# A change to a kernel

A Trainium2 kernel in Tile. Each change is traced through the code before it is run; then its result is given, and at the end why.

## The inputs

From the reference program:

~~~python
kernel_name = 'mk_rec_standalone_d1_rec_9f20fc'
def setup_inputs(seed: int = 0):
    np.random.seed(seed)
    _w = jnp.asarray
    def _rec_inputs():
        import jax
        import jax.numpy as jnp
        _rk = jax.random.key(seed)
        r_sparse_embedding = -9.29491e-06 + 0.100016 * jax.random.normal(jax.random.fold_in(_rk, 1), (1024, 39, 64), jnp.float32)
        return r_sparse_embedding
    r_sparse_embedding = _rec_inputs()
    def _L0_rec_setup():
        import jax, jax.numpy as jnp
        import numpy as np
        B, F, E = (2048, 39, 64)
        HID = [64, 64, 64]
        def _cin_layer(Xk, X0, W, b):
            O = W.shape[0]
            Hk, Fdim = (Xk.shape[1], X0.shape[1])
            Wr = W.reshape(O, Hk, Fdim)
            return jnp.einsum('bhe,bfe,ohf->boe', Xk, X0, Wr) + b[None, :, None]
        key = jax.random.key(seed)
        ks = jax.random.split(key, 10)
        x = jax.random.normal(ks[0], (B, F, E), dtype=jnp.float32) * 0.1
        in0, in12 = (F * F, F * HID[0])
        W0 = jax.random.normal(ks[1], (HID[0], in0), dtype=jnp.float32) * 0.02
        b0 = jnp.zeros((HID[0],), dtype=jnp.float32)
        W1 = jax.random.normal(ks[2], (HID[1], in12), dtype=jnp.float32) * 0.02
        b1 = jnp.zeros((HID[1],), dtype=jnp.float32)
        W2 = jax.random.normal(ks[3], (HID[2], in12), dtype=jnp.float32) * 0.02
        b2 = jnp.zeros((HID[2],), dtype=jnp.float32)
        fc_w = jax.random.normal(ks[4], (1, sum(HID)), dtype=jnp.float32) * 0.05
        fc_b = jnp.zeros((1,), dtype=jnp.float32)
        return {'sparse_embedding': x, 'W0': W0, 'b0': b0, 'W1': W1, 'b1': b1, 'W2': W2, 'b2': b2, 'fc_w': fc_w, 'fc_b': fc_b}
    _L0_rec_all = _L0_rec_setup()
    _L0_rec_in = {k: v for k, v in _L0_rec_all.items() if k in ('W0', 'b0', 'W1', 'b1', 'W2', 'b2', 'fc_w', 'fc_b', )}
    del _L0_rec_all
    return {
        "r_sparse_embedding": r_sparse_embedding,
        "L0_rec_W0": _L0_rec_in["W0"],
        "L0_rec_b0": _L0_rec_in["b0"],
        "L0_rec_W1": _L0_rec_in["W1"],
        "L0_rec_b1": _L0_rec_in["b1"],
        "L0_rec_W2": _L0_rec_in["W2"],
        "L0_rec_b2": _L0_rec_in["b2"],
        "L0_rec_fc_w": _L0_rec_in["fc_w"],
        "L0_rec_fc_b": _L0_rec_in["fc_b"],
    }
~~~

## The kernel

This version passes the check below.

~~~python
from contextlib import ExitStack
import concourse.bass as bass
import concourse.tile as tile
from concourse import mybir
from concourse._compat import with_exitstack
F32 = mybir.dt.float32
I32 = mybir.dt.int32
AF = mybir.ActivationFunctionType
ALU = mybir.AluOpType
AX = mybir.AxisListType
B, F, E, H = 1024, 39, 64, 64
FH = F * H
FT = F + 1
NG = 3
K = NG * F
NX = 128 - K
NT = 5
STEP = (0, 2, 2, 3, 1)
BASE = (0, 35, 11, 1, 17)
OFFSET = (0, 1, 3, 2, -1)
ONLY = 9
PAIRS = ((0, 1), (0, 2), (3, 1), (3, 2), (0, 4), (3, 4))
NPAIR = len(PAIRS)
SQUARE = 32
NCHUNK = NPAIR + 2
MM = 512
SUB = 1024
BLK = 2048
NA = 10
NQ = NA // 2
NW = 3
NF = F // NW
BB = BLK // E
SB = SUB // E
NBLK = B // BB
NTAB = 3
NY = 3
YB = B // 4
U_STEPS = ((10, -29), (20, -8), (23, -2), (25, -36), (28, 32))
V_STEPS = ((0, -3), (20, 6), (25, 33), (28, -35), (31, -39))
def label(i, row):
    if row < K:
        return (row % F + BASE[i] + STEP[i] * (row // F)) % F
    e = row - K
    if i == NT - 1 and e < ONLY:
        return F
    return 3 * e + (e >= ONLY) + (e > ONLY) + OFFSET[i]
def small_labels(r):
    u = 4 + r + 2 * min(r, 23) + sum(by for at, by in U_STEPS if r >= at)
    return u, u + sum(by for at, by in V_STEPS if r >= at)
def split(labels, taken):
    rows = []
    for row, ab in enumerate(labels):
        key = tuple(sorted(ab))
        if key not in taken:
            taken.add(key)
            rows.append((row, *ab))
    runs = []
    while rows:
        n = 1
        if len(rows) > 1:
            by = [y - x for x, y in zip(rows[0], rows[1])]
            kind = (rows[0][1] == rows[0][2], rows[0][2] == F)
            while (
                n < len(rows)
                and by[0] == 1
                and by[1] > 0
                and by[2] == (0 if kind[1] else by[1])
                and [y - x for x, y in zip(rows[n - 1], rows[n])] == by
                and (rows[n][1] == rows[n][2], rows[n][2] == F) == kind
            ):
                n += 1
        row, p, q = rows[0]
        runs.append((row, n, p, q, by[1] if n > 1 else 1, by[2] if n > 1 else 1))
        rows = rows[n:]
    return runs
_taken = set()
RUNS = [
    split([(label(i, row), label(k, row)) for row in range(128)], _taken) for i, k in PAIRS
]
RUNS.append(split([small_labels(r) for r in range(SQUARE)], _taken))
RUNS.append(split([(small_labels(r)[0], F) for r in range(SQUARE)], _taken))
assert _taken == {(a, b) for a in range(F) for b in range(a, FT)}
assert max(2 * s + b for s, b in zip(STEP, BASE)) <= F
@with_exitstack
def cin_kernel(ctx: ExitStack, tc: tile.TileContext, x, w0t, b0, w1, b1, w2, b2, fc_w, fc_b, out):
    nc = tc.nc
    PSUM = bass.MemoryType.PSUM
    DRAM = bass.MemoryType.DRAM
    const = ctx.enter_context(tc.tile_pool(name="const", bufs=1))
    dram = ctx.enter_context(tc.tile_pool(name="dram", bufs=1, space=DRAM))
    prods = ctx.enter_context(tc.tile_pool(name="prods", bufs=4))
    psum = ctx.enter_context(tc.tile_pool(name="psum", bufs=8, space=PSUM))
    ctx.enter_context(tc.manual_schedule())
    xv = x.rearrange("b f e -> f b e")
    xd = [dram.tile([2 * FT, BLK], F32, name=f"xd{k}") for k in range(NTAB)]
    xh = [dram.tile([F, SUB], F32, name=f"xh{k}") for k in range(2)]
    def bank(name):
        return psum.tile([128, MM], F32, name=name, tag="po")
    def load(n, engine=nc.sync):
        first = n % 2 * FT
        engine.dma_start(
            xd[n // 2 % NTAB][first : first + F].rearrange("f (b e) -> f b e", e=E),
            xv[:, n * BB : (n + 1) * BB, :],
        )
    def gather_rows(dst, table, k):
        nc.gpsimd.indirect_dma_start(
            dst, None, table, bass.IndirectOffsetOnAxis(ap=lists[:, k : k + 1], axis=0)
        )
    def roll(n, tiles=range(NT)):
        for i in tiles:
            k = n % 2 * NT + i
            gather_rows(rt[n % 2][:, i], xd[n // 2 % NTAB][: FT if k < NT else 2 * FT], k)
    def roll_small(n):
        table = xd[n // 2 % NTAB].rearrange("f (t c) -> (f t) c", c=SUB)
        for k, dst in enumerate((ut, vt)):
            gather_rows(dst[n // 2 % 2], table, 2 * NT + k)
    wa = const.tile([128, NCHUNK, 3 * H], F32, name="wa")
    columns = const.tile([128, 3], F32, name="columns")
    v2 = const.tile([128, 128], F32, name="v2")
    v2v = v2.rearrange("p (low s b) -> p low s b", s=2, b=32)
    twice = const.tile([128, H, 2], F32, name="twice")
    b2s = const.tile([H, 1], F32, name="b2s")
    b1s = const.tile([128, 1], F32, name="b1s")
    b0s = const.tile([128, 1], F32, name="b0s")
    fc0s = columns[:, 1:2]
    fcb = const.tile([NY * 32, 1], F32, name="fcb")
    wfin = const.tile([H + F, 1], F32, name="wfin")
    kfin = const.tile([NY * 32, 1], F32, name="kfin")
    lists = const.tile([128, 2 * NT + 2], I32, name="lists")
    rt = [const.tile([128, NT, BLK], F32, name=f"r{k}") for k in range(2)]
    ut = [const.tile([128, SUB], F32, name=f"u{k}") for k in range(2)]
    vt = [const.tile([128, SUB], F32, name=f"v{k}") for k in range(2)]
    ones = const.tile([16, 2, 128], F32, name="ones")
    ones1 = const.tile([16, 2, 128], F32, name="ones1")
    both = const.tile([128, F * FT], F32, name="both")
    pairs = const.tile([128, NCHUNK, 128], F32, name="pairs")
    unit = const.tile([128, 128], F32, name="unit")
    def product(n, c, cols=slice(0, BLK), p=None):
        if p is None:
            p = prods.tile([128, BLK], F32, name="p", tag="p")
        if c < NPAIR:
            i, k = PAIRS[c]
            r = rt[n % 2]
            nc.vector.tensor_tensor(p[:, cols], r[:, i, cols], r[:, k, cols], ALU.mult)
        else:
            nc.vector.tensor_tensor(p[:, 0:SUB], ut[n // 2 % 2], vt[n // 2 % 2], ALU.mult)
        return p
    prep = tc.tile_pool(name="prep", bufs=1)
    with prep as prep:
        w2s = prep.tile([128, FH // 2], F32, name="w2s")
        w1s = prep.tile([128, FH // 2], F32, name="w1s")
        w0s = prep.tile([NW * F, NF * H], F32, name="w0s")
        flat = prep.tile([128, 4, NA, 32], F32, name="flat")
        fcrow = prep.tile([1, 3 * H], F32, name="fcrow")
        fcrow2 = prep.tile([1, 2, H, 2], F32, name="fcrow2")
        fc2 = prep.tile([128, H], F32, name="fc2")
        warm = prep.tile([1, 1], F32, name="warm")
        place = prep.tile([128, 1], I32, name="place")
        apart = prep.tile([128, 128], I32, name="apart")
        shifts = prep.tile([128, 3, NT], F32, name="shifts")
        steps_at = prep.tile([128, 2, 5], F32, name="steps_at")
        steps_by = prep.tile([128, 2, 5], F32, name="steps_by")
        lane = prep.tile([128, 1], I32, name="lane")
        parity = prep.tile([128, 2], I32, name="parity")
        mask = prep.tile([128, 2], F32, name="mask")
        nc.vector.memset(ones, 1.0)
        nc.vector.memset(fc2, 0.0)
        nc.vector.memset(v2, 0.0)
        nc.vector.memset(warm, 0.0)
        nc.vector.memset(wfin[0:H], 1.0)
        nc.sync.dma_start(fcrow, fc_w)
        def load_half(k):
            nc.scalar.dma_start(
                xh[k].rearrange("f (b e) -> b f e", e=E), x[k * SB : (k + 1) * SB]
            )
        nc.scalar.dma_start(w2s, w2.rearrange("o (s n) -> (o s) n", s=2))
        load_half(0)
        nc.scalar.dma_start(w0s, w0t.rearrange("b (s a) h -> (b s) (a h)", s=NW))
        nc.scalar.dma_start(w1s, w1.rearrange("o (s n) -> (o s) n", s=2))
        load_half(1)
        nc.gpsimd.iota(place, pattern=[[0, 1]], base=0, channel_multiplier=1)
        nc.gpsimd.iota(apart, pattern=[[1, 128]], base=0, channel_multiplier=-1)
        nc.scalar.copy(warm, warm)
        nc.scalar.copy(
            pairs.rearrange("p c n -> p (c n)"),
            nc.const_aps.tensor(0.0, (128, NCHUNK * 128), F32),
        )
        pv = [bank("pv") for _ in range(2)]
        pt = [bank("pt") for _ in range(2)] + pv
        idle = bank("idle")
        pw = [bank("pw") for _ in range(2)]
        small = bank("small")
        def spin(n=1, cols=MM // 2):
            for _ in range(n):
                nc.tensor.matmul(
                    idle[:, 0:cols],
                    nc.const_aps.tensor(1.0, (128, 128), F32),
                    nc.const_aps.tensor(1.0, (128, cols), F32),
                    start=True,
                    stop=True,
                )
        spin()
        tmp = prep.tile([128, 16], F32, name="tmp")
        wide = prep.tile([128, 5, NT], F32, name="wide")
        fields_of = prep.tile([128, NT], F32, name="fields_of")
        used = [0]
        def new():
            used[0] += 1
            return tmp[:, used[0] - 1 : used[0]]
        def step(x, at, by, out=None):
            out = new() if out is None else out
            nc.vector.tensor_scalar(out, x, at, by, ALU.is_ge, ALU.mult)
            return out
        def fused(out, x, scalar, y, op0, op1):
            nc.vector.scalar_tensor_tensor(out, x, scalar, y, op0, op1)
        row, j, f0, late, v, extra = (new() for _ in range(6))
        nc.vector.tensor_scalar(parity[:, 1:2], place, 1, None, ALU.bitwise_and)
        nc.gpsimd.tensor_copy(mask[:, 1:2], parity[:, 1:2])
        nc.gpsimd.tensor_scalar(mask[:, 0:1], mask[:, 1:2], -1.0, 1.0, ALU.mult, ALU.add)
        for i in range(NT):
            at = OFFSET[i] - 3 * K + (0 if i < NT - 1 else -F)
            for k, by in enumerate((STEP[i], BASE[i], at)):
                nc.gpsimd.memset(shifts[:, k, i : i + 1], float(by))
        one = ones[0:1, 0, 0:1]
        def double(dst, src):
            for s in range(2):
                nc.gpsimd.tensor_copy(dst[:, :, s], src)
        def turn(dst, row):
            nc.tensor.matmul(dst, row, one, start=True, stop=True)
        def turn_row(h, at, row, k):
            turn(small[h : h + H, at : at + 1], row[:, k * H : k * H + H])
        def turn_twice(at, row, k):
            turn(small[:, at : at + 1], row[:, k].rearrange("p h s -> p (h s)"))
        double(fcrow2[:, 1], fcrow[:, 2 * H : 3 * H])
        double(fcrow2[:, 0], fcrow[:, H : 2 * H])
        for k, series in enumerate((U_STEPS, V_STEPS)):
            for i, (at, by) in enumerate(series):
                nc.gpsimd.memset(steps_at[:, k, i : i + 1], float(at))
                nc.gpsimd.memset(steps_by[:, k, i : i + 1], float(by))
        bothv = both.rearrange("p (a b) -> p a b", b=FT)
        nc.gpsimd.memset(bothv[0:H, :, F], 0.0)
        for h in (0, H):
            turn_row(h, 1, fcrow, 0)
        for at, k in ((0, 1), (6, 0)):
            turn_twice(at, fcrow2, k)
        turn_row(0, 2, fcrow, 2)
        spin(1, MM // 4)
        nc.vector.tensor_copy(row, place)
        step(row, F, 1.0, j)
        step(row, K + ONLY, 1.0, late)
        fused(j, row, 2.0 * F, j, ALU.is_ge, ALU.add)
        fused(v, row, float(K + ONLY + 1), late, ALU.is_ge, ALU.add)
        step(row, K, 1.0, extra)
        fused(f0, j, -float(F), row, ALU.mult, ALU.add)
        fused(v, row, 3.0, v, ALU.mult, ALU.add)
        nc.vector.tensor_scalar(wide[:, 0], shifts[:, 1], f0, None, ALU.add)
        nc.vector.tensor_scalar(wide[:, 3], shifts[:, 2], v, None, ALU.add)
        fused(wide[:, 1], shifts[:, 0], j, wide[:, 0], ALU.mult, ALU.add)
        nc.vector.tensor_scalar(
            wide[:, 3, NT - 1 : NT], wide[:, 3, NT - 1 : NT], late, float(F), ALU.mult, ALU.add
        )
        nc.vector.tensor_scalar(fc2[:, 0::32], mask, small[:, 0:1], None, ALU.mult)
        step(wide[:, 1], F, -float(F), wide[:, 2])
        nc.vector.tensor_tensor(wide[:, 1], wide[:, 1], wide[:, 2], ALU.add)
        nc.vector.tensor_tensor(wide[:, 4], wide[:, 3], wide[:, 1], ALU.subtract)
        fused(fields_of, wide[:, 4], extra, wide[:, 1], ALU.mult, ALU.add)
        nc.vector.tensor_copy(lists[:, 0:NT], fields_of)
        nc.vector.tensor_scalar(lists[:, NT : 2 * NT], fields_of, float(FT), None, ALU.add)
        def fill_ones(k, engine, src):
            engine.dma_start(xd[k][F::FT].rearrange("r (p c) -> p r c", c=128), src)
        fill_ones(0, nc.gpsimd, ones)
        nc.vector.tensor_scalar(unit, apart, 0, None, ALU.is_equal)
        for h in (0, H):
            rows = slice(h, h + H)
            nc.vector.tensor_copy(
                twice[rows], unit[rows, rows].unsqueeze(2).to_broadcast([H, H, 2])
            )
        r, most, seat, far = (new() for _ in range(4))
        both_of = prep.tile([128, 2], F32, name="both_of")
        jumps = prep.tile([128, 2], F32, name="jumps")
        nc.vector.tensor_scalar(lane, place, SQUARE - 1, None, ALU.bitwise_and)
        nc.vector.tensor_copy(r, lane)
        step(row, 32.0, 1.0, seat)
        nc.vector.tensor_scalar(steps_at, steps_at, r, None, ALU.is_le)
        nc.vector.tensor_scalar(most, r, 23.0, 2.0, ALU.min, ALU.mult)
        halves = [slice(0, SUB), slice(SUB, BLK)]
        for k, cols in enumerate(halves):
            for i in range(4):
                gather_rows(rt[0][:, i, cols], xh[k], i)
                if k and i == 1:
                    load(1, nc.gpsimd)
        for k in (1, 0):
            nc.sync.dma_start(xd[0][0:F, halves[k]], xh[k])
        roll(0, (4,))
        blocks = prep.tile([128, 2, 320], F32, name="blocks")
        w2v = w2s.rearrange("p (h f) -> p h f", f=F)
        for k in range(2):
            for u in range(2):
                f0 = u * 19 + k * 10
                nc.tensor.matmul(
                    pv[k][H * u : H * u + H, 0:320],
                    fc2,
                    w2v[:, :, f0 : f0 + 10],
                    start=True,
                    stop=True,
                )
        spin()
        def turn_w0(k):
            n = min(128, NF * H - k * 128)
            nc.tensor.transpose(
                pw[k // 4][0:n, k % 4 * NW * F : (k % 4 + 1) * NW * F],
                w0s[:, k * 128 : k * 128 + n],
                unit[0 : NW * F, 0 : NW * F],
            )
        for k in range(2):
            nc.vector.transpose(
                blocks[:, k].rearrange("p (f h) -> p f h", h=32),
                pv[k][:, 0:320].rearrange("p (h f) -> p f h", f=10),
            )
        nc.vector.tensor_tensor(steps_at, steps_at, steps_by, ALU.mult)
        fused(seat, row, 96.0, seat, ALU.is_ge, ALU.add)
        step(row, 64.0, 2.0 * FT - 1.0, far)
        nc.vector.tensor_reduce(jumps, steps_at, AX.X, ALU.add)
        fused(most, r, 4.0, most, ALU.add, ALU.add)
        column = blocks.rearrange("h k (f j) -> h (k f) j", j=32)[:, :, 0]
        def spread_v2(u, lo, n):
            rows = slice(H * u, H * u + H)
            nc.tensor.matmul(
                pv[u][:, 0:n],
                twice[rows].rearrange("p h s -> p (h s)"),
                column[rows, lo : lo + n],
                start=True,
                stop=True,
            )
        spread_v2(0, 0, 20)
        spread_v2(1, 1, 19)
        for k in range(7):
            turn_w0(k)
        for u, at, low, lo, n in ((0, 0, 1, 0, 20), (1, 0, 1, 20, 12), (1, 12, 0, 0, 7)):
            nc.vector.tensor_tensor(
                v2v[:, low, :, lo : lo + n],
                pv[u][:, at : at + n].unsqueeze(1).to_broadcast([128, 2, n]),
                mask.unsqueeze(2).to_broadcast([128, 2, n]),
                ALU.mult,
            )
        nc.vector.tensor_scalar(v2v[:, 0, :, F - 32], mask, small[:, 6:7], None, ALU.mult)
        both3 = both.rearrange("p (s a b) -> p s a b", s=NW, b=FT)
        for k, n in enumerate((8, 5)):
            for t in range(2):
                m = (n + 1 - t) // 2
                nc.scalar.copy(
                    both3[0:H, :, 8 * k + t : 8 * k + t + 2 * m - 1 : 2, 0:F],
                    pw[k][H * t : H * t + H, 0 : m * NW * F].rearrange(
                        "h (a b s) -> h s a b", b=F, s=NW
                    ),
                )
        nc.vector.tensor_tensor(seat, seat, far, ALU.add)
        nc.vector.tensor_tensor(both_of[:, 0:1], most, jumps[:, 0:1], ALU.add)
        nc.vector.tensor_tensor(both_of[:, 1:2], both_of[:, 0:1], jumps[:, 1:2], ALU.add)
        nc.vector.tensor_scalar(lists[:, 2 * NT :], both_of, 2.0, seat, ALU.mult, ALU.add)
        roll_small(0)
        roll(1)
        for h in (0, H):
            nc.gpsimd.dma_start(b0s[h : h + H], b0.rearrange("(h o) -> h o", o=1))
        nc.gpsimd.dma_start(b1s, b1.rearrange("(h o) -> h o", o=1).to_broadcast([H, 2]))
        nc.gpsimd.dma_start(b2s, b2.rearrange("(h o) -> h o", o=1))
        nc.gpsimd.dma_start(
            fcb, fc_b.rearrange("(p o) -> p o", o=1).to_broadcast([NY * 32, 1])
        )
        fill_ones(2, nc.gpsimd, ones)
        w1v = w1s.rearrange("o (h f) -> o h f", f=F)
        groups = [(k, min(NA * k, F - NA)) for k in range(4)]
        for k, a in groups:
            nc.tensor.matmul(
                pt[k][:, 0 : 32 * NA],
                v2,
                w1v[:, :, a : a + NA],
                start=True,
                stop=True,
            )
        for k, a in groups:
            nc.vector.transpose(
                flat[:, k], pt[k][:, 0 : 32 * NA].rearrange("p (h f) -> p f h", f=NA)
            )
        for k, a in groups:
            new = NA * k - a
            rows = slice(NA * k, a + NA)
            copy = nc.scalar.copy if k < 3 else nc.vector.tensor_copy
            copy(bothv[H:128, rows, 0:32], flat[H:128, k, new:])
            if k > 1:
                first = slice(0, 3) if k == 2 else slice(k, k + 1)
                nc.scalar.copy(
                    bothv[H:128, NA * first.start : rows.stop, 32:FT].rearrange(
                        "h (k a) b -> h k a b", k=first.stop - first.start
                    ),
                    flat[0:H, first, new:, 0 : FT - 32],
                )
        first = [prods.tile([128, BLK], F32, name="p", tag="p") for _ in range(3)]
    def weight_rows(c):
        for at, n, a, b, sa, sb in RUNS[c]:
            out = pairs[:, c, at : at + n]
            def diagonal(p, q, sp, sq):
                at, by = p * FT + q, sp * FT + sq
                return both[:, at : at + by * (n - 1) + 1 : by]
            if b == F or a == b:
                nc.scalar.copy(out, diagonal(a, b, sa, sb))
            else:
                nc.vector.tensor_tensor(
                    out, diagonal(a, b, sa, sb), diagonal(b, a, sb, sa), ALU.add
                )
    def spread(c):
        for n in (SQUARE, 2 * SQUARE):
            nc.scalar.copy(pairs[:, c, n : 2 * n], pairs[:, c, 0:n])
    turned = []
    def weight_turn(c):
        place = len(turned) % 4 * 128
        if not place:
            tr = bank("tr")
        else:
            tr = turned[-1]
        turned.append(tr)
        nc.tensor.transpose(tr[:, place : place + 128], pairs[:, c], unit)
        nc.scalar.copy(wa[:, c, 0 : 2 * H], tr[:, place : place + 2 * H])
        nc.scalar.copy(wa[:, c, 2 * H :], tr[:, place : place + H])
    work = ctx.enter_context(tc.tile_pool(name="work", bufs=2))
    sums = const.tile([H + F, B], F32, name="sums")
    po, g = {}, {}
    def open_block(n):
        if n not in po:
            po[n] = [bank("po") for _ in range(BLK // MM)]
    def multiply(n, c, p, quarters=range(BLK // MM)):
        open_block(n)
        for m in quarters:
            side = m % 2 * H
            nc.tensor.matmul(
                po[n][m],
                wa[:, c, side : side + 2 * H],
                p[:, bass.ts(m, MM)],
                start=n % 2 == 0 and c == 0,
                stop=n % 2 == 1 and c == NPAIR - 1,
            )
    def join(n, p):
        open_block(n + 1)
        def tiles(t, side):
            rows = slice(SQUARE * t, SQUARE * t + SQUARE)
            return rows, po[n + t // 2][2 * t % 4 + side]
        for side in range(2):
            for t in range(4):
                for half in range(2):
                    rows, dst = tiles(t, side)
                    at = (side + half) * H
                    nc.tensor.matmul(
                        dst[half * H : half * H + H],
                        wa[rows, NPAIR, at : at + H],
                        p[rows, bass.ts(side, MM)],
                        start=t >= 2,
                        stop=t < 2 and half == side,
                    )
        for t in range(4):
            for side in range(2):
                rows, dst = tiles(t, side)
                half = (1 - side) * H
                nc.tensor.matmul(
                    dst[half : half + H],
                    wa[rows, NPAIR + 1, H : 2 * H],
                    ut[n // 2 % 2][rows, bass.ts(side, MM)],
                    start=False,
                    stop=t < 2,
                )
    def fields(n):
        g[n] = []
        for m in range(BLK // SUB):
            gt = work.tile([H + F, SUB], F32, name="g", tag="g")
            nc.scalar.copy(gt[H : H + F], rt[n % 2][0:F, 0, bass.ts(m, SUB)])
            g[n].append(gt)
    def finish_bank(n, m, z):
        one, other = slice(m % 2 * H, m % 2 * H + H), slice((m + 1) % 2 * H, (m + 1) % 2 * H + H)
        nc.scalar.activation(z[one], po[n][m][other], AF.Identity, bias=fc0s[other])
        at = bass.ts(m % 2, MM)
        return lambda: nc.vector.scalar_tensor_tensor(
            g[n][m // 2][0:H, at], po[n][m][one], b0s[one], z[one], ALU.add, ALU.mult
        )
    def finish(n):
        z = [work.tile([128, MM], F32, name="z", tag="z") for _ in range(BLK // SUB)]
        then = [finish_bank(n, m, z[m // 2]) for m in range(BLK // MM)]
        for m in range(BLK // MM):
            then[m]()
            if m % 2:
                b_at = n * BB + m // 2 * SB
                nc.vector.tensor_reduce(
                    sums[:, b_at : b_at + SB],
                    g[n][m // 2].rearrange("p (b e) -> p b e", e=E),
                    AX.X,
                    ALU.add,
                )
    def finish_quarter(n, m):
        z = work.tile([128, MM], F32, name="z", tag="z")
        finish_bank(n, m, z)()
        b_at = n * BB + m * MM // E
        nc.vector.tensor_reduce(
            sums[:, b_at : b_at + MM // E],
            g[n][m // 2][:, bass.ts(m % 2, MM)].rearrange("p (b e) -> p b e", e=E),
            AX.X,
            ALU.add,
        )
    def last_weights(pk):
        for low, at, n in ((1, 0, 32), (0, 32, F - 32)):
            nc.tensor.matmul(
                pk[at : at + n, 0:1], v2v[:, low, 0, 0:n], b1s, start=True, stop=True
            )
        fc1 = v2v[:, 0, 0, F - 32 : FT - 32]
        total = pk[0 : NY * 32, 1:2]
        nc.tensor.matmul(total, b1s.to_broadcast([128, NY * 32]), fc1, start=True, stop=False)
        nc.tensor.matmul(
            total, b2s.to_broadcast([H, NY * 32]), columns[0:H, 2:3], start=False, stop=True
        )
        nc.scalar.copy(wfin[H : H + F], pk[0:F, 0:1])
        nc.scalar.activation(kfin, total, AF.Identity, bias=fcb, scale=float(E))
    AHEAD = 4
    TAIL = 2
    steps = []
    for n in range(0, NBLK, 2):
        steps += [(n, c) for c in range(NPAIR + 1)] + [(n + 1, c) for c in range(NPAIR)]
    over = {at: n for at, (n, c) in enumerate(steps) if c == NPAIR - n % 2}
    p = {}
    for k, (n, c) in enumerate(steps[:3]):
        p[n, c] = first[k]
        if k != 1:
            weight_rows(c)
        if not k:
            weight_turn(c)
            spin()
        if k < 2:
            for m in range(2):
                product(n, c, slice(m * MM, (m + 1) * MM), p[n, c])
                if not k and not m:
                    weight_rows(steps[1][1])
        else:
            product(n, c, halves[0], p[n, c])
    nc.scalar.copy(columns[0:H, 1:3], small[0:H, 1:3])
    nc.scalar.copy(fc0s[H:128], small[H:128, 1:2])
    for n, c in steps[:3]:
        product(n, c, halves[1], p[n, c])
    n, c = steps[3]
    weight_rows(c)
    p[n, c] = product(n, c, halves[0])
    product(n, c, halves[1], p[n, c])
    for k, (n, c) in enumerate(steps[:3]):
        multiply(n, c, p[n, c], (0,))
        if k < 2:
            weight_turn(steps[k + 1][1])
        multiply(n, c, p[n, c], (1,))
    for at, (n, c) in enumerate(steps[:-TAIL]):
        if c == 0 and 2 <= n and n + 4 < NBLK:
            load(n + 4)
        quarters = range(BLK // MM)
        if at < 3:
            quarters = quarters[2:]
        if at < NPAIR and at > 1:
            multiply(n, c, p[n, c], quarters[:1])
            weight_turn(steps[at + 1][1])
            quarters = quarters[1:]
            if at == NPAIR - 1:
                multiply(n, c, p[n, c], quarters[:2])
                weight_turn(NPAIR + 1)
                quarters = quarters[2:]
        if c == NPAIR:
            join(n, p.pop((n, c)))
        else:
            multiply(n, c, p.pop((n, c)), quarters)
        if not at:
            fields(0)
            nc.scalar.copy(ones1, ones)
            fill_ones(1, nc.sync, ones1)
            for k in (2, 3):
                load(k)
        if at == NPAIR - 2:
            weight_rows(NPAIR + 1)
            for k in (NPAIR, NPAIR + 1):
                spread(k)
        if at - 1 in over:
            finish(over[at - 1])
            fields(over[at - 1] + 1)
        if at + AHEAD < len(steps):
            n, c = steps[at + AHEAD]
            if at + AHEAD <= NPAIR:
                weight_rows(c)
            p[n, c] = product(n, c)
            if c == NPAIR - 1 and n + 2 < NBLK:
                roll(n + 2)
                if n % 2 == 0:
                    roll_small(n + 2)
                if n < 2:
                    load(n + 4, nc.gpsimd)
    for m in range(BLK // MM):
        for n, c in steps[-TAIL:]:
            multiply(n, c, p[n, c], (m,))
        finish_quarter(NBLK - 1, m)
    last_weights(bank("pk"))
    y = const.tile([NY * 32, YB], F32, name="y")
    yl = const.tile([1, YB], F32, name="yl")
    outv = out.rearrange("(t b) o -> t (b o)", b=YB)
    done = YB - MM // E
    py = bank("py")
    for t in range(NY):
        nc.tensor.matmul(
            py[32 * t : 32 * t + 32, 0:YB],
            wfin.to_broadcast([H + F, 32]),
            sums[:, t * YB : t * YB + YB],
            start=True,
            stop=True,
        )
    nc.scalar.activation(y, py[0 : NY * 32, 0:YB], AF.Identity, bias=kfin)
    nc.sync.dma_start(outv[0:NY], y[0 : NY * 32 : 32])
    for lo, hi in ((0, done), (done, YB)):
        py = bank("py")[0:1, 0 : hi - lo]
        nc.tensor.matmul(
            py, wfin, sums[:, NY * YB + lo : NY * YB + hi], start=True, stop=True
        )
        if hi < YB:
            nc.scalar.activation(yl[:, lo:hi], py, AF.Identity, bias=kfin[0:1])
        else:
            nc.vector.tensor_scalar(yl[:, lo:hi], py, kfin[0:1], None, ALU.add)
    nc.scalar.dma_start(outv[NY : NY + 1], yl)
def kernel(
    r_sparse_embedding,
    L0_rec_W0,
    L0_rec_b0,
    L0_rec_W1,
    L0_rec_b1,
    L0_rec_W2,
    L0_rec_b2,
    L0_rec_fc_w,
    L0_rec_fc_b,
):
    import numpy as np
    import concourse.bacc as bacc
    from concourse.bass_utils import run_bass_kernel_spmd
    ins = {
        "x": r_sparse_embedding,
        "w0t": np.asarray(L0_rec_W0).reshape(H, F, F).transpose(2, 1, 0),
        "b0": L0_rec_b0,
        "w1": L0_rec_W1,
        "b1": L0_rec_b1,
        "w2": L0_rec_W2,
        "b2": L0_rec_b2,
        "fc_w": L0_rec_fc_w,
        "fc_b": L0_rec_fc_b,
    }
    nc = bacc.Bacc("TRN2", target_bir_lowering=False, num_devices=1)
    arrays, args = {}, []
    for name, a in ins.items():
        a = np.ascontiguousarray(a)
        arrays[f"in_{name}"] = a
        args.append(
            nc.dram_tensor(f"in_{name}", a.shape, mybir.dt.from_np(a.dtype), kind="ExternalInput").ap()
        )
    args.append(nc.dram_tensor("out_y", (B, 1), F32, kind="ExternalOutput").ap())
    with tile.TileContext(nc) as tc:
        cin_kernel(tc, *args)
    r = run_bass_kernel_spmd(nc, [arrays], core_ids=[0])
    return r.results[0]["out_y"]
~~~

## The check

Each version is built for the chip and then run in the instruction-level simulator with its race detector on. The run must end, and the outputs must be finite and agree with the reference within bounds. A version can fail by a data race, a semaphore race, a deadlock, NaN or inf, wrong values, a read of memory that it has not written, or a refusal by the build. The simulator fills memory that was never written with NaN and refuses most reads of bytes that still belong to an earlier tile. Tile gives a tile its slot at its first write; tiles of one tag take their slots in the order in which the code first writes them, while other ready work may be reordered; a deadlock over slots is found when the kernel is built.

## Change 1, to the kernel above

~~~diff
--- before.py
+++ after.py
@@ -35,6 +35,9 @@
 NBLK = B // BB
 NTAB = 3
 NY = 3
+TILES = 4
+ROWS = 128 // TILES
+NPART = NBLK // 2
 YB = B // 4
 U_STEPS = ((10, -29), (20, -8), (23, -2), (25, -36), (28, 32))
 V_STEPS = ((0, -3), (20, 6), (25, 33), (28, -35), (31, -39))
@@ -111,6 +114,17 @@
         for i in tiles:
             k = n % 2 * NT + i
             gather_rows(rt[n % 2][:, i], xd[n // 2 % NTAB][: FT if k < NT else 2 * FT], k)
+    def part(t):
+        return rt[t // 2][:, :, t % 2 * SUB : (t % 2 + 1) * SUB]
+    def roll_part(k, t):
+        table = xd[k % NTAB].rearrange("f (t c) -> (f t) c", c=SUB)
+        for i in range(NT):
+            nc.gpsimd.indirect_dma_start(
+                part(t)[:, i],
+                None,
+                table,
+                bass.IndirectOffsetOnAxis(ap=narrow[:, t, i : i + 1], axis=0),
+            )
     def roll_small(n):
         table = xd[n // 2 % NTAB].rearrange("f (t c) -> (f t) c", c=SUB)
         for k, dst in enumerate((ut, vt)):
@@ -128,6 +142,10 @@
     wfin = const.tile([H + F, 1], F32, name="wfin")
     kfin = const.tile([NY * 32, 1], F32, name="kfin")
     lists = const.tile([128, 2 * NT + 2], I32, name="lists")
+    fields_of = const.tile([128, NT], F32, name="fields_of")
+    seat = const.tile([128, 1], F32, name="seat")
+    narrow_of = const.tile([128, TILES, NT], F32, name="narrow_of")
+    narrow = const.tile([128, TILES, NT], I32, name="narrow")
     rt = [const.tile([128, NT, BLK], F32, name=f"r{k}") for k in range(2)]
     ut = [const.tile([128, SUB], F32, name=f"u{k}") for k in range(2)]
     vt = [const.tile([128, SUB], F32, name=f"v{k}") for k in range(2)]
@@ -146,6 +164,38 @@
         else:
             nc.vector.tensor_tensor(p[:, 0:SUB], ut[n // 2 % 2], vt[n // 2 % 2], ALU.mult)
         return p
+    def part_product(t, kind, at):
+        p = prods.tile([128, BLK], F32, name="p", tag="p")
+        r = part(t)
+        if kind == "whole":
+            out = p.rearrange("p (k c) -> p k c", k=2)
+            if at < 2:
+                one = r[:, 3 * at].unsqueeze(1).to_broadcast([128, 2, SUB])
+                nc.vector.tensor_tensor(out, one, r[:, 1:3], ALU.mult)
+            else:
+                one = r[:, 4].unsqueeze(1).to_broadcast([128, 2, SUB])
+                nc.vector.tensor_tensor(out, r[:, 0:4:3], one, ALU.mult)
+            units = [(2 * at + k, side) for k in range(2) for side in range(2)]
+        elif kind == "side":
+            cols = bass.ts(at, MM)
+            shape = [128, 2, 2, MM]
+            nc.vector.tensor_tensor(
+                p.rearrange("p (i k c) -> p i k c", i=2, k=2),
+                r[:, 0:4:3, cols].unsqueeze(2).to_broadcast(shape),
+                r[:, 1:3, cols].unsqueeze(1).to_broadcast(shape),
+                ALU.mult,
+            )
+            units = [(c, at) for c in range(4)]
+        else:
+            shape = [128, 2, 2, MM]
+            nc.vector.tensor_tensor(
+                p.rearrange("p (s i c) -> p i s c", i=2, s=2),
+                r[:, 0:4:3].rearrange("p i (s c) -> p i s c", s=2),
+                r[:, 4].rearrange("p (s c) -> p s c", s=2).unsqueeze(1).to_broadcast(shape),
+                ALU.mult,
+            )
+            units = [(4 + i, side) for side in range(2) for i in range(2)]
+        return p, units
     prep = tc.tile_pool(name="prep", bufs=1)
     with prep as prep:
         w2s = prep.tile([128, FH // 2], F32, name="w2s")
@@ -203,7 +253,6 @@
         spin()
         tmp = prep.tile([128, 16], F32, name="tmp")
         wide = prep.tile([128, 5, NT], F32, name="wide")
-        fields_of = prep.tile([128, NT], F32, name="fields_of")
         used = [0]
         def new():
             used[0] += 1
@@ -276,7 +325,7 @@
             nc.vector.tensor_copy(
                 twice[rows], unit[rows, rows].unsqueeze(2).to_broadcast([H, H, 2])
             )
-        r, most, seat, far = (new() for _ in range(4))
+        r, most, far = (new() for _ in range(3))
         both_of = prep.tile([128, 2], F32, name="both_of")
         jumps = prep.tile([128, 2], F32, name="jumps")
         nc.vector.tensor_scalar(lane, place, SQUARE - 1, None, ALU.bitwise_and)
@@ -424,6 +473,8 @@
         nc.scalar.copy(wa[:, c, 0 : 2 * H], tr[:, place : place + 2 * H])
         nc.scalar.copy(wa[:, c, 2 * H :], tr[:, place : place + H])
     work = ctx.enter_context(tc.tile_pool(name="work", bufs=2))
+    late = ctx.enter_context(tc.tile_pool(name="late", bufs=1))
+    wn = late.tile([128, NPAIR, TILES, 3 * H], F32, name="wn")
     sums = const.tile([H + F, B], F32, name="sums")
     po, g = {}, {}
     def open_block(n):
@@ -468,35 +519,112 @@
                     start=False,
                     stop=t < 2,
                 )
+    def part_weights(t, s):
+        nc.scalar.copy(
+            wn[ROWS * s : ROWS * s + ROWS, :, t], wa[ROWS * t : ROWS * t + ROWS, 0:NPAIR]
+        )
+    def part_lists():
+        for t in range(TILES):
+            nc.scalar.copy(narrow_of[0:ROWS, t], fields_of[ROWS * t : ROWS * t + ROWS])
+        for s in range(1, TILES):
+            nc.scalar.copy(narrow_of[ROWS * s : ROWS * s + ROWS], narrow_of[0:ROWS])
+        nc.vector.tensor_scalar(narrow, narrow_of, 2.0, seat, ALU.mult, ALU.add)
+    opened = set()
+    def open_part(k, side):
+        if (k, side) not in opened:
+            opened.add((k, side))
+            po[2 * k + side] = [bank("po") for _ in range(TILES)]
+            return True
+        return False
+    def part_multiply(k, t, units, p, last):
+        for u, (c, side) in enumerate(units):
+            begin = open_part(k, side)
+            end = last and not any(s == side for _, s in units[u + 1 :]) and last[side]
+            for s in range(TILES):
+                rows = slice(ROWS * s, ROWS * s + ROWS)
+                w = wa[rows, c] if s == t or c == NPAIR else wn[rows, c, t]
+                for half in range(2):
+                    at = ((s + side) % 2 + half) * H
+                    nc.tensor.matmul(
+                        po[2 * k + side][s][half * H : half * H + H],
+                        w[:, at : at + H],
+                        p[rows, bass.ts(u, MM)],
+                        start=begin,
+                        stop=bool(end),
+                    )
+    def part_linear(k):
+        for s in range(TILES):
+            rows = slice(ROWS * s, ROWS * s + ROWS)
+            for side in range(2):
+                half = (1 - (s + side) % 2) * H
+                nc.tensor.matmul(
+                    po[2 * k + side][s][half : half + H],
+                    wa[rows, NPAIR + 1, H : 2 * H],
+                    ut[k % 2][rows, bass.ts(side, MM)],
+                    start=False,
+                    stop=False,
+                )
+    def part_fields(k):
+        for side in range(2):
+            for b in range(2):
+                if side:
+                    gt = work.tile([H + F, SUB], F32, name="g", tag="g")
+                else:
+                    gt = spare[b]
+                g[k, side, b] = gt
+                rows = xd[k % NTAB][b * FT : b * FT + F]
+                nc.sync.dma_start(
+                    gt[H : H + F].rearrange("p (h c) -> p h c", h=2),
+                    rows.rearrange("f (h s c) -> f h s c", s=2, c=MM)[:, :, side],
+                )
+    def part_finish(k, side):
+        z = [work.tile([128, MM], F32, name="z", tag="z") for _ in range(2)]
+        then = [
+            finish_bank(2 * k + side, s, (s + side) % 2, z[s // 2], g[k, side, s // 2], s % 2)
+            for s in range(TILES)
+        ]
+        for do in then:
+            do()
+    def part_sum(k, side, b):
+        at = 2 * k * BB + b * BB
+        nc.vector.tensor_reduce(
+            sums[:, at : at + BB].rearrange("p (h s b) -> p h s b", h=2, s=2)[:, :, side],
+            g[k, side, b].rearrange("p (h b e) -> p h b e", h=2, e=E),
+            AX.X,
+            ALU.add,
+        )
     def fields(n):
         g[n] = []
         for m in range(BLK // SUB):
             gt = work.tile([H + F, SUB], F32, name="g", tag="g")
             nc.scalar.copy(gt[H : H + F], rt[n % 2][0:F, 0, bass.ts(m, SUB)])
             g[n].append(gt)
-    def finish_bank(n, m, z):
-        one, other = slice(m % 2 * H, m % 2 * H + H), slice((m + 1) % 2 * H, (m + 1) % 2 * H + H)
+    def finish_bank(n, m, odd, z, gt, place):
+        one, other = slice(odd * H, odd * H + H), slice(H - odd * H, 2 * H - odd * H)
         nc.scalar.activation(z[one], po[n][m][other], AF.Identity, bias=fc0s[other])
-        at = bass.ts(m % 2, MM)
+        at = bass.ts(place, MM)
         return lambda: nc.vector.scalar_tensor_tensor(
-            g[n][m // 2][0:H, at], po[n][m][one], b0s[one], z[one], ALU.add, ALU.mult
+            gt[0:H, at], po[n][m][one], b0s[one], z[one], ALU.add, ALU.mult
         )
     def finish(n):
         z = [work.tile([128, MM], F32, name="z", tag="z") for _ in range(BLK // SUB)]
-        then = [finish_bank(n, m, z[m // 2]) for m in range(BLK // MM)]
-        for m in range(BLK // MM):
-            then[m]()
-            if m % 2:
-                b_at = n * BB + m // 2 * SB
-                nc.vector.tensor_reduce(
-                    sums[:, b_at : b_at + SB],
-                    g[n][m // 2].rearrange("p (b e) -> p b e", e=E),
-                    AX.X,
-                    ALU.add,
-                )
+        then = [
+            finish_bank(n, m, m % 2, z[m // 2], g[n][m // 2], m % 2) for m in range(BLK // MM)
+        ]
+        for do in then:
+            do()
+    def sum_up(n):
+        for m in range(BLK // SUB):
+            b_at = n * BB + m * SB
+            nc.vector.tensor_reduce(
+                sums[:, b_at : b_at + SB],
+                g[n][m].rearrange("p (b e) -> p b e", e=E),
+                AX.X,
+                ALU.add,
+            )
     def finish_quarter(n, m):
         z = work.tile([128, MM], F32, name="z", tag="z")
-        finish_bank(n, m, z)()
+        finish_bank(n, m, m % 2, z, g[n][m // 2], m % 2)()
         b_at = n * BB + m * MM // E
         nc.vector.tensor_reduce(
             sums[:, b_at : b_at + MM // E],
@@ -519,10 +647,28 @@
         nc.scalar.activation(kfin, total, AF.Identity, bias=fcb, scale=float(E))
     AHEAD = 4
     TAIL = 2
+    def whole_steps(k):
+        n = 2 * k
+        return [(n, c) for c in range(NPAIR + 1)] + [(n + 1, c) for c in range(NPAIR)]
+    def part_steps(k):
+        found = []
+        for t in range(TILES):
+            if t in (0, TILES - 1):
+                if t:
+                    found.append((k, t, "square", 0))
+                found += [(k, t, "side", 0), (k, t, "both", 0), (k, t, "side", 1)]
+            else:
+                found += [(k, t, "whole", at) for at in range(3)]
+        return found
+    WHOLE = (0, NPART - 1)
     steps = []
-    for n in range(0, NBLK, 2):
-        steps += [(n, c) for c in range(NPAIR + 1)] + [(n + 1, c) for c in range(NPAIR)]
-    over = {at: n for at, (n, c) in enumerate(steps) if c == NPAIR - n % 2}
+    for k in range(NPART):
+        steps += whole_steps(k) if k in WHOLE else part_steps(k)
+    over = {at: s[0] for at, s in enumerate(steps) if len(s) == 2 and s[1] == NPAIR - s[0] % 2}
+    spare = [
+        pairs.rearrange("p c n -> p (c n)")[0 : H + F],
+        both[0 : H + F, 0:SUB],
+    ]
     p = {}
     for k, (n, c) in enumerate(steps[:3]):
         p[n, c] = first[k]
@@ -551,9 +697,9 @@
         if k < 2:
             weight_turn(steps[k + 1][1])
         multiply(n, c, p[n, c], (1,))
-    for at, (n, c) in enumerate(steps[:-TAIL]):
-        if c == 0 and 2 <= n and n + 4 < NBLK:
-            load(n + 4)
+    units_of = {}
+    sums_due = []
+    def whole_step(at, n, c):
         quarters = range(BLK // MM)
         if at < 3:
             quarters = quarters[2:]
@@ -579,20 +725,83 @@
             weight_rows(NPAIR + 1)
             for k in (NPAIR, NPAIR + 1):
                 spread(k)
-        if at - 1 in over:
-            finish(over[at - 1])
-            fields(over[at - 1] + 1)
-        if at + AHEAD < len(steps):
-            n, c = steps[at + AHEAD]
-            if at + AHEAD <= NPAIR:
+            part_lists()
+    def part_step(k, t, kind, which):
+        tile_ = p.pop((k, t, kind, which))
+        if kind == "square":
+            part_multiply(k, t, [(NPAIR, 0), (NPAIR, 1)], tile_, None)
+            part_linear(k)
+        else:
+            last = t == TILES - 1 and kind != "whole"
+            last = last and {0: kind == "both", 1: kind == "side" and which == 1}
+            part_multiply(k, t, units_of.pop((k, t, kind, which)), tile_, last)
+        if t == TILES - 1 and kind == "both":
+            part_finish(k, 0)
+            sums_due.extend((k, 0, b) for b in range(2))
+        if t == TILES - 1 and kind == "side" and which == 1:
+            part_finish(k, 1)
+            sums_due.extend((k, 1, b) for b in range(2))
+    def make(at):
+        step = steps[at]
+        if len(step) == 2:
+            n, c = step
+            if at <= NPAIR:
                 weight_rows(c)
             p[n, c] = product(n, c)
-            if c == NPAIR - 1 and n + 2 < NBLK:
-                roll(n + 2)
+            k = n // 2 + 1
+            if c == NPAIR - 1 and k < NPART:
                 if n % 2 == 0:
-                    roll_small(n + 2)
-                if n < 2:
-                    load(n + 4, nc.gpsimd)
+                    roll_part(k, 0)
+                    roll_small(2 * k)
+                    roll_part(k, 1)
+                else:
+                    roll_part(k, 2)
+                    roll_part(k, 3)
+                load(n + 4, nc.gpsimd)
+            return
+        k, t, kind, which = step
+        if kind == "square":
+            p[step] = product(2 * k, NPAIR)
+            return
+        p[step], units_of[step] = part_product(t, kind, which)
+        done = which == (2 if kind == "whole" else 1) and k + 1 < NPART
+        if done and k + 1 not in WHOLE:
+            roll_part(k + 1, t)
+        elif done and t % 2:
+            roll(2 * k + 2 + t // 2)
+        if done and t == 1:
+            roll_small(2 * k + 2)
+    for at, step in enumerate(steps[:-TAIL]):
+        first_of_part = len(step) == 4 and step[1:] == (0, "side", 0)
+        if first_of_part and step[0] + 2 < NPART:
+            load(2 * step[0] + 4)
+            load(2 * step[0] + 5)
+        if len(step) == 2:
+            whole_step(at, *step)
+        else:
+            part_step(*step)
+        if at in over and over[at] % 2:
+            finish(over[at])
+        if at - 1 in over and not over[at - 1] % 2:
+            n = over[at - 1]
+            finish(n)
+            sum_up(n)
+            fields(n + 1)
+        if at + AHEAD < len(steps):
+            make(at + AHEAD)
+        if at - 1 in over and over[at - 1] % 2:
+            sum_up(over[at - 1])
+        elif sums_due and not (len(step) == 4 and step[1] == TILES - 1):
+            part_sum(*sums_due.pop(0))
+            if not sums_due and len(step) == 2:
+                fields(step[0])
+        if NPAIR < at < 2 * NPAIR + 1:
+            j = at - NPAIR - 1
+            moves = [(t, s) for t in range(TILES) for s in range(TILES) if s != t]
+            for move in moves[2 * j : 2 * j + 2]:
+                part_weights(*move)
+        if len(step) == 4 and step[1:] == (1, "whole", 1):
+            part_fields(step[0])
     for m in range(BLK // MM):
         for n, c in steps[-TAIL:]:
             multiply(n, c, p[n, c], (m,))
~~~

### Trace

1. The hunks, in order.
- Constants: TILES=4, ROWS=32, and NPART=16 (NBLK=32).
- `part`, `roll_part`: gathers into a 1024-column slice of `rt`, indexed by `narrow`.
- Const tiles: `fields_of` and `seat` move out of prep; `narrow_of` and `narrow` [128,4,5] are new.
- `part_product`: "whole", "side" and "both" products into tag "p".
- Prep: the old allocations of `fields_of` and `seat` go.
- Pool `late` with `wn` [128,6,4,192].
- `part_weights`, `part_lists`, `open_part`, `part_multiply`, `part_linear`, `part_fields`, `part_finish`, `part_sum`: four "po" banks per side, g tiles, and `spare` views.
- `finish_bank` gets explicit arguments; `finish` loses its reduce to `sum_up`.
- Step lists: parts 0 and 15 stay whole, parts 1 to 14 use part steps.
- Main loop: `whole_step`, `part_step`, `make`; `part_lists()` is added to `whole_step`.

2. Space. `wn` takes 6*4*192*4 = 18432 bytes per partition, and `late` opens after prep has closed. `rt` takes 80 KiB, `prods` 32, the `ut`/`vt` tiles 16, `work` 12, and the rest about 25. With 18 more the sum is near 185 KiB, against about 208 usable by the Trainium skill's SBUF page. It fits.

3. Names. `for at, step in enumerate(steps[:-TAIL])` rebinds `step`, formerly a function. Is the function called later? Its last call is `step(row, 64.0, ...)` in prep, and `make` has its own local `step`. `late` was a column and becomes a pool after its last use. Harmless.

4. Are the index values right? `seat` is 0, 1, 80, 81 for the four strips: 0, then +1 from row 32, +79 from row 64, +1 from row 96. The table view `"f (t c) -> (f t) c"` has 160 rows, and index 2*field+seat reaches at most 2*39+81 = 159. So strip s reads quarter s of the two-block table. Within bounds, provided `narrow` holds these numbers.

5. Who writes `narrow`, and when? The only writer is the last line of `part_lists`, `nc.vector.tensor_scalar(narrow, narrow_of, 2.0, seat, ALU.mult, ALU.add)`. Its only call sits at the end of the block opened by `if at == NPAIR - 2:` in `whole_step`, at the indentation of `for k in (NPAIR, NPAIR + 1):`. NPAIR is 6, so the call is made at at=4.

6. When is the first read? `make(at + AHEAD)` is called after `whole_step` on each trip, with AHEAD=4.
- Trip at=0: `whole_step(0,0,0)`, then `make(4)`: steps[4]=(0,4), c=4, no roll.
- Trip at=1: `whole_step(1,0,1)`, then `make(5)`: steps[5]=(0,5). `c == NPAIR - 1 and k < NPART` holds with c=5, k=1. n is even, so `roll_part(k, 0)`, `roll_small(2 * k)` and `roll_part(k, 1)` are issued here.
- Trips at=2 and at=3 build steps 6 and 7.
- Trip at=4: `whole_step(4,0,4)` reaches `part_lists()`.

Thus ten gathers with `ap=narrow[:, t, i : i + 1]` for t=0 and 1 are written three trips before the first write of `narrow`.

7. Could something else supply those bytes? No memset, copy or DMA names `narrow`, nor `narrow_of` outside `part_lists`. The old kernel issued `roll(2)` at the same trip, but that used `lists`, written in prep. Could scheduling rescue it? The kernel enters `tc.manual_schedule()`, and dependencies are tracked in the order in which the code accesses a tile; a read preceding a write yields a write-after-read edge, which would hold the DVE write until after the gather. No order puts the write first. The index tile is therefore read unwritten, and it has no slot from a first write at that point.

8. Does this only matter for t=0 and 1? `roll_part(k, 2)` and `(k, 3)` come from `make(12)` at at=8, after trip 4, so they would read written indices. The t=0 and t=1 gathers alone are broken, and certainly so.

9. Remaining places: PSUM groups. In `part_multiply`, strip s writes bank `po[2*k+side][s]` from row tile s only, so two row tiles never meet in a bank. `open_part` returns True on the first unit of a side, and all eight matmuls of that unit carry start: four banks, two 64-partition halves, hence separate quadrants. For t=0, "side" 0 opens side 0 and "both" opens side 1 at its third unit. At t=3 the stop flag falls on (5,0) in "both" and on (3,1) in the last "side". Order square, side 0, both, side 1 completes each side before `part_finish`. Consistent.

10. Operands. The "side" product uses three free dims per operand, such as [2,2,512] with a zero step for the broadcast, on SBUF. Its order (0,1),(0,2),(3,1),(3,2) matches PAIRS 0 to 3; "both" gives pairs 4 and 5. The weight offset `((s + side) % 2 + half) * H` reaches at most 128+64 = 192. Legal and matching.

11. The g tiles. Four `part_sum` calls of part k fall due at steps 0 to 3 of part k+1, and `part_fields` runs at index 4, `(1, "whole", 1)`. `spare` overlays `pairs` and `both`; the last `weight_rows` and `weight_turn` reads come at trips 4 and 5, long before. For part 15 the fourth sum pops at (30,3), and then `fields(30)` is called, ahead of `finish(30)`. The order holds.

12. Weighing. Space, names, banks, operands and g tiles close. The open fault is that of steps 5 to 8: `narrow` is read by GpSimd gathers at trip 1 and first written at trip 4. It is met on every schedule and before any part product runs, so later garbage indices, out-of-range rows or wrong values come after it. The forecast is a read of never-written memory, whether reported at build for a tile without a write or by the simulator.

Verdict before the run: it reads memory that it has not written, or goes out of bounds (chance of passing: 3 in 100).

### Result

The version read memory that it had not written, or went out of bounds.

~~~text
RuntimeError: Attempt to read data for sbuf tensor narrow_87 (id: 20) accessed memory that's uninitialized
~~~

## Trying a fix

Steps 5 to 8 found it: `narrow_87` in the message is the index tile `narrow`, read by `roll_part` for k=1 before `part_lists()` writes it. With the gathers left in `make(5)`, the repair must write it before trip 1 makes that call; trip 0 suffices, since `fields_of` and `seat` are finished in prep.

~~~diff
--- before.py
+++ after.py
@@ -720,4 +720,5 @@
             nc.scalar.copy(ones1, ones)
             fill_ones(1, nc.sync, ones1)
+            part_lists()
             for k in (2, 3):
                 load(k)
@@ -726,5 +727,4 @@
             for k in (NPAIR, NPAIR + 1):
                 spread(k)
-            part_lists()
     def part_step(k, t, kind, which):
         tile_ = p.pop((k, t, kind, which))
~~~

The seven copies and the VectorE write of `narrow` now precede every gather through it, so Tile records the gathers as readers of finished indices. No tile or byte is added. `wn` has no such slip: its moves end at trip 12 and its first read is at trip 13. What remains is a fault in the part path that the early stop hid, such as a wrong index or weight; the orders recounted from the code hold. Chance of passing: 85 in 100.

The patched version passed the check.

The run confirms that `narrow` is filled in time and that the part path hid no second fault the check finds; the patched version was not run on a chip. The patch cures the fault: the gathers read finished indices. It gives up no part of the change, but puts the seven copies ahead of the next trips' weight copies in ScalarE's program order. A call before `roll_small(0)` in preparation would be another place, if the definition of `part_lists`, which now follows the preparation, were moved above it.

## Why change 1 failed

The rule is in the code: a write issued after a read cannot feed it, because Tile orders accesses as the program makes them. Before the change the same trip issued `roll(2)`, whose `lists` were complete in preparation, so moving work between trips could not outrun them.

A chip would be harmed too (not run): the gathers would take row numbers from whatever the bytes hold, and the Trainium skill's page on debugging hangs gives an invalid address as the likely cause of a DMA that aborts.

The trace in hindsight. Steps 5 and 6 decided it, and they hold; step 8 also holds.

The result settles step 12's doubt over where the report would arise: the program was built, and the read was refused as uninitialized in the run. Step 7's remark about a missing slot did not stop the build, and the forecast of an unwritten read did not depend on it.

The build bears out the closure on space. Those on banks, operands and g tiles gain no support from the failing run, which stopped at the read; the patched version leaves their lines unchanged and passed, which agrees with them.

To carry over. When a change fills a tile inside a software-pipelined loop, compare the place that writes it with the trip on which the look-ahead call first issues a read of it, subtracting the look-ahead distance; within one trip, compare the order of the two calls.
